# Reordering the first step of each attention pair: last-tile stacking, probability transposes, leftover value product and next pair's first projection, on ScalarE, VectorE and TensorE

A Trainium2 kernel in raw Bass, reviewed for correctness before it was run.

## The reference

~~~python
import numpy as np
import jax
import jax.numpy as jnp
def _softmax(x, axis=-1):
    return jax.nn.softmax(x, axis=axis)
def _gelu(x):
    return jax.nn.gelu(x, approximate=True)
def _silu(x):
    return jax.nn.silu(x)
def _sigmoid(x):
    return jax.nn.sigmoid(x)
def _layernorm(x, axis=-1, eps=1e-05):
    m = jnp.mean(x, axis=axis, keepdims=True)
    v = jnp.var(x, axis=axis, keepdims=True)
    return (x - m) / jnp.sqrt(v + eps)
def _scatter_add(tgt, idx, src, axis=0):
    return tgt.at[idx].add(src)
def _segment_sum(src, seg, n):
    return jax.ops.segment_sum(src, seg, n)
kernel_name = 'mk_prb_d1_jaxref_r4_57c1df'
def setup_inputs(seed: int=0):
    np.random.seed(seed)
    _w = jnp.asarray
    def _L0_attn_setup():
        import jax, jax.numpy as jnp
        import numpy as np
        HEADS = 16
        DIM_HEAD = 64
        B, T, C = (4, 512, 256)
        def apply_rope(x):
            d = x.shape[-1]
            seq_len = x.shape[1]
            inv_freq = 1.0 / 10000.0 ** (jnp.arange(0, d, 2, dtype=jnp.float32) / d)
            pos = jnp.arange(seq_len, dtype=jnp.float32)
            ang = pos[:, None] * inv_freq[None, :]
            sin = jnp.sin(ang)[None]
            cos = jnp.cos(ang)[None]
            x1, x2 = (x[..., 0::2], x[..., 1::2])
            rot = jnp.stack([x1 * cos - x2 * sin, x1 * sin + x2 * cos], axis=-1)
            return rot.reshape(x.shape)
        key = jax.random.key(seed)
        ks = jax.random.split(key, 6)
        inner = HEADS * DIM_HEAD
        w = 0.02
        return {'x': jax.random.normal(ks[0], (B, T, C), dtype=jnp.float32), 'Wq': jax.random.normal(ks[1], (C, inner), dtype=jnp.float32) * w, 'Wk': jax.random.normal(ks[2], (C, inner), dtype=jnp.float32) * w, 'Wv': jax.random.normal(ks[3], (C, inner), dtype=jnp.float32) * w, 'Wo': jax.random.normal(ks[4], (inner, C), dtype=jnp.float32) * w, 'bo': jnp.zeros((C,), dtype=jnp.float32)}
    _L0_attn_in = _L0_attn_setup()
    def _L0_ffn_setup():
        import jax, jax.numpy as jnp
        import numpy as np
        B, S, D, E, H, K = (64, 512, 256, 32, 1024, 8)
        key = jax.random.key(seed)
        k0, k1, k2, k3 = jax.random.split(key, 4)
        x = jax.random.normal(k0, (B, S, D), jnp.float32)
        gate_w = jax.random.normal(k1, (E, D), jnp.float32) * (1.0 / np.sqrt(D))
        gate_b = jnp.zeros((E,), jnp.float32)
        w1 = jax.random.normal(k2, (E, D + 1, H), jnp.float32) * (1.0 / np.sqrt(D + 1))
        w2 = jax.random.normal(k3, (E, H + 1, D), jnp.float32) * (1.0 / np.sqrt(H + 1))
        return {'x': x, 'gate_w': gate_w, 'gate_b': gate_b, 'w1': w1, 'w2': w2}
    _L0_ffn_in = _L0_ffn_setup()
    _d = {'L0_attn_x': _L0_attn_in['x'], 'L0_attn_Wq': _L0_attn_in['Wq'], 'L0_attn_Wk': _L0_attn_in['Wk'], 'L0_attn_Wv': _L0_attn_in['Wv'], 'L0_attn_Wo': _L0_attn_in['Wo'], 'L0_attn_bo': _L0_attn_in['bo'], 'L0_ffn_gate_w': _L0_ffn_in['gate_w'], 'L0_ffn_gate_b': _L0_ffn_in['gate_b'], 'L0_ffn_w1': _L0_ffn_in['w1'], 'L0_ffn_w2': _L0_ffn_in['w2']}
    _x0 = _d['L0_attn_x']
    _d['L0_attn_x'] = jax.random.normal(jax.random.fold_in(jax.random.key(seed), 1), (4, 1024, 256), dtype=_x0.dtype)
    del _x0
    return _d
def reference(L0_attn_x, L0_attn_Wq, L0_attn_Wk, L0_attn_Wv, L0_attn_Wo, L0_attn_bo, L0_ffn_gate_w, L0_ffn_gate_b, L0_ffn_w1, L0_ffn_w2):
    def _L0_attn_ref(x, Wq, Wk, Wv, Wo, bo):
        import jax, jax.numpy as jnp
        import numpy as np
        HEADS = 16
        DIM_HEAD = 64
        B, T, C = (4, 512, 256)
        def apply_rope(x):
            d = x.shape[-1]
            seq_len = x.shape[1]
            inv_freq = 1.0 / 10000.0 ** (jnp.arange(0, d, 2, dtype=jnp.float32) / d)
            pos = jnp.arange(seq_len, dtype=jnp.float32)
            ang = pos[:, None] * inv_freq[None, :]
            sin = jnp.sin(ang)[None]
            cos = jnp.cos(ang)[None]
            x1, x2 = (x[..., 0::2], x[..., 1::2])
            rot = jnp.stack([x1 * cos - x2 * sin, x1 * sin + x2 * cos], axis=-1)
            return rot.reshape(x.shape)
        b, t, c = x.shape
        h, d = (HEADS, DIM_HEAD)
        scale = d ** (-0.5)
        def split_heads(z):
            return z.reshape(b, t, h, d).transpose(0, 2, 1, 3).reshape(b * h, t, d)
        q = split_heads(x @ Wq)
        k = split_heads(x @ Wk)
        v = split_heads(x @ Wv)
        q = apply_rope(q)
        k = apply_rope(k)
        sim = jnp.einsum('bid,bjd->bij', q, k) * scale
        causal = jnp.tril(jnp.ones((t, t), dtype=bool))
        sim = jnp.where(causal[None], sim, -jnp.inf)
        attn = jax.nn.softmax(sim, axis=-1)
        out = jnp.einsum('bij,bjd->bid', attn, v)
        out = out.reshape(b, h, t, d).transpose(0, 2, 1, 3).reshape(b, t, h * d)
        return out @ Wo + bo
    def _L0_ffn_ref(x, gate_w, gate_b, w1, w2):
        import jax, jax.numpy as jnp
        import numpy as np
        B, S, D, E, H, K = (64, 512, 256, 32, 1024, 8)
        b, s, d = x.shape
        logits = jnp.einsum('bsd,ed->bse', x, gate_w) + gate_b
        probs = jax.nn.softmax(logits, axis=-2)
        vals_t, idx_t = jax.lax.top_k(probs.transpose(0, 2, 1), K)
        vals = vals_t.transpose(0, 2, 1)
        idx = idx_t.transpose(0, 2, 1)
        flat_idx = idx.reshape(b, K * E)
        tok = jnp.take_along_axis(x, flat_idx[:, :, None], axis=1)
        tok = tok.reshape(b, K, E, d)
        merged = jnp.einsum('bked,bke->bed', tok, vals)
        ones = jnp.ones(merged.shape[:-1] + (1,), merged.dtype)
        h = jnp.einsum('bei,eih->beh', jnp.concatenate([merged, ones], -1), w1)
        h = jax.nn.gelu(h, approximate=False)
        o = jnp.einsum('bej,ejo->beo', jnp.concatenate([h, ones], -1), w2)
        out_tok = jnp.einsum('beo,bke->bkeo', o, vals).reshape(b, K * E, d)
        out = jnp.zeros_like(x).at[jnp.arange(b)[:, None], flat_idx].add(out_tok)
        return out
    x = L0_attn_x
    xn = _layernorm(x, axis=-1)
    x = x + _L0_attn_ref(xn, L0_attn_Wq, L0_attn_Wk, L0_attn_Wv, L0_attn_Wo, L0_attn_bo) + _L0_ffn_ref(xn, L0_ffn_gate_w, L0_ffn_gate_b, L0_ffn_w1, L0_ffn_w2)
    return x
_drawn_inputs = setup_inputs
def setup_inputs(seed=0):
    import zlib
    import numpy as np
    out = dict(_drawn_inputs(seed))
    spreads = {'L0_attn_bo': (0.0, 0.1), 'L0_ffn_gate_b': (0.0, 0.1)}
    factors = {'L0_attn_Wq': 8.0, 'L0_attn_Wk': 8.0, 'L0_attn_Wv': 3.311, 'L0_attn_Wo': 3.303}
    for name, (base, spread) in spreads.items():
        noise = np.random.default_rng([zlib.crc32(name.encode()), seed]).standard_normal(out[name].shape)
        drawn = base * np.exp(spread * noise) if base else spread * noise
        out[name] = jnp.asarray(drawn.astype(out[name].dtype))
    for name, factor in factors.items():
        out[name] = (out[name] * factor).astype(out[name].dtype)
    return out
~~~

## The kernel before

This version passed the check below.

Parts that the change does not touch are left out, as marked.

~~~python
from contextlib import ExitStack
import concourse.bass as bass
from concourse import mybir
F32 = mybir.dt.float32
F32R = mybir.dt.float32r
BF16 = mybir.dt.bfloat16
ALU = mybir.AluOpType
ACT = mybir.ActivationFunctionType
AX_X = mybir.AxisListType.X
B, T, C = 4, 1024, 256
HEADS, DH = 16, 64
INNER = HEADS * DH
E, TOPK, HID = 32, 8, 1024
P128 = 128
NT = T // P128
KT = C // P128
PAIRS = HEADS // 2
QKV = 3 * P128
BANK = 512
SCALE = DH ** -0.5
EPS = 1e-5
MASKED = -1.0e30
USED = -3.0e38
Q4 = HID // 4
GE = 4
# ... lines 26 to 30 left out
def prepare_block(nc, x, wq, wk, wv, wo, gate_w, gate_b, xt_s, w_s, wo_s, logit_s, xn_s):
    with ExitStack() as ctx:
        def sb(name, shape, dt=F32):
            return ctx.enter_context(nc.sbuf_tensor(name, shape, dt))
        def ps(name, shape):
            return ctx.enter_context(nc.psum_tensor(name, shape, F32))
        def sem(name):
            return ctx.enter_context(nc.semaphore(name))
# ... lines 39 to 92 left out
        STAT = 9
        STORES = 4
# ... lines 95 to 134 left out
        def _(pool):
# ... lines 136 to 138 left out
            for n in range(3):
                for k in range(KT):
                    last = pool.tensor_scalar(whl[:, :, 0, k, n * P128:(n + 1) * P128],
                                              wraw[:, n, k, :].rearrange("p (r c) -> p r c", c=P128),
                                              SCALE if n == 0 else 1.0, 1.0, ALU.mult, ALU.mult)
                last.then_inc(w_hi, 1)
            pool.wait_ge(wo_loaded, 16)
            pool.tensor_copy(wohl[:, 0, :, :], woraw[:, :, :]).then_inc(wo_hi, 1)
        @block.vector
        def _(dve):
# ... lines 149 to 190 left out
            for n in range(3):
                dve.wait_ge(w_hi, n + 1)
                for k in range(KT):
                    last = dve.scalar_tensor_tensor(
                        whl[:, :, 1, k, n * P128:(n + 1) * P128], wraw[:, n, k, :].rearrange("p (r c) -> p r c", c=P128),
                        SCALE if n == 0 else 1.0, whl[:, :, 0, k, n * P128:(n + 1) * P128].bitcast(F32),
                        ALU.mult, ALU.subtract)
                last.then_inc(w_lo, 1)
            dve.wait_ge(wo_hi, 1)
            dve.tensor_tensor(wohl[:, 1, :, :], woraw[:, :, :], wohl[:, 0, :, :].bitcast(F32), ALU.subtract).then_inc(wo_lo, 1)
# ... lines 201 to 225 left out
def route_block(nc, logit_s, xn_s, wsp_s, mgt_s):
    with ExitStack() as ctx:
        def sb(name, shape, dt=F32):
            return ctx.enter_context(nc.sbuf_tensor(name, shape, dt))
        def ps(name, shape):
            return ctx.enter_context(nc.psum_tensor(name, shape, F32))
        def sem(name):
            return ctx.enter_context(nc.semaphore(name))
        ident = sb("r_ident", [P128, P128])
        L = sb("r_L", [P128, T])
# ... lines 236 to 238 left out
        W = sb("r_W", [P128, T])
        WT = sb("r_WT", [P128, NT, P128])
# ... lines 241 to 281 left out
        def _(dve):
            dve.wait_ge(l_loaded, 16)
            dve.max(top[:, :], L[:, :]).then_inc(dv, 1)
            dve.wait_ge(dv, 1)
            dve.tensor_scalar(nmax[:, :], top[:, 0:1], -1.0, None, ALU.mult).then_inc(dv, 1)
            dve.match_replace(out=Lr[:, :], in_to_replace=top[:, :], in_values=L[:, :], imm_value=USED).then_inc(dv, 1)
            dve.wait_ge(dv, 3)
# ... lines 289 to 315 left out
def attend_block(nc, x, bo, w1, w2, rot_cos, rot_sin, xt_s, w_s, wo_s, wsp_s, mgt_s, o_s, out):
    CH = [(i + 4) // 4 for i in range(NT)]
    CHUNKS = 2 * sum(CH)
    STEPS = 2 * NT
    def chunk0(i, h):
        return 2 * sum(CH[:i]) + h * CH[i]
    FULL = [(0, False, "turn", 0), (1, False, "layer2", 0), (2, False, "layer1", 0), (3, False, "turn", 1),
            (4, True, "layer2", 1), (4, False, "layer1", 1), (5, True, "turn", 2), (5, False, "layer2", 2),
            (6, True, "layer1", 2), (6, False, "layer1", 3), (7, True, "turn", 3), (7, False, "layer2", 3)]
    FINAL = [s for s in FULL if s[2] != "layer1"]
    def slots_of(G, final):
        return [(s, GE + G * len(FULL) + n) for n, s in enumerate(FINAL if final else FULL)]
    def slots_at(G, final, i, before):
        return [] if G is None else [(s[2], s[3], n) for s, n in slots_of(G, final) if s[0] == i and s[1] == before]
    def slot_count(G, final, kind, k):
        return [n + 1 for s, n in slots_of(G, final) if s[2] == kind and s[3] == k][0]
    with ExitStack() as ctx:
        def sb(name, shape, dt=F32):
            return ctx.enter_context(nc.sbuf_tensor(name, shape, dt))
        def ps(name, shape):
            return ctx.enter_context(nc.psum_tensor(name, shape, F32))
        def sem(name):
            return ctx.enter_context(nc.semaphore(name))
        with nc.sbuf_tensor("t_w1t", [P128, 2, KT, HID], F32) as w1t, nc.sbuf_tensor("t_w2t", [P128, 2, 4, 2, C], F32) as w2t:
# ... lines 340 to 352 left out
        QH = sb("t_QH", [P128, 2, T], F32R)
        QL = sb("t_QL", [P128, 2, T], F32R)
        KS = sb("t_KS", [P128, 2, 2, T], F32R)
        V = sb("t_V", [P128, 2, NT, P128])
# ... lines 357 to 366 left out
        PT = sb("t_PT", [P128, 2, 2, T])
        rT = sb("t_rT", [P128, P128])
        OT = sb("t_OT", [P128, PAIRS, T])
# ... lines 370 to 403 left out
        slot_done = sem("t_slot_done")
        slot_read = sem("t_slot_read")
        part_stored = sem("t_part_stored")
        x_loaded = [sem(f"t_x_loaded{i}") for i in range(2)]
        proj_done = sem("t_proj_done")
        rope_done = sem("t_rope_done")
        rk_done = sem("t_rk_done")
        kh_done = sem("t_kh_done")
        rot_done = sem("t_rot_done")
        stackT_done = sem("t_stackT_done")
        stack_hi = sem("t_stack_hi")
        stack_lo = sem("t_stack_lo")
        s_done = sem("t_s_done")
        max_done = sem("t_max_done")
# ... lines 418 to 431 left out
        LAST = B * PAIRS - 1
        def first_bank(t):
            return pS[t // 2 % 2][:, t % 2 * BANK:(t % 2 + 1) * BANK]
        def pairs(engine, attend):
            attend(0, 0, 0, first=True, group=0)
            with engine.Fori(0, PAIRS // 2 - 1) as g:
                attend(g * 2 + 1, g * 2 + 1, 1, group=g * 2 + 1)
                attend(g * 2 + 2, g * 2 + 2, 0, group=g * 2 + 2)
            attend(PAIRS - 1, PAIRS - 1, 1, crossing=0, group=PAIRS - 1, final=True)
            attend(PAIRS, 0, 0, yb=0)
            with engine.Fori(1, B - 1) as b:
# ... lines 443 to 447 left out
            with engine.Fori(0, PAIRS // 2 - 1) as g:
                attend((B - 1) * PAIRS + g * 2 + 1, g * 2 + 1, 1)
                attend((B - 1) * PAIRS + g * 2 + 2, g * 2 + 2, 0)
            attend(LAST, PAIRS - 1, 1, last=True)
        @block.sync
        def _(sp):
# ... lines 454 to 475 left out
            def next_xt(b, t):
                sp.wait_ge(proj_done, (b * PAIRS + PAIRS - 1) * NT + t + 1)
                load_xt(b + 1, t)
            def group_loads(G, final=False, after1=True, after2=True, tiles=False):
                def used(kind, k):
                    sp.wait_ge(slot_done, slot_count(G, final, kind, k))
                def take(*ts):
                    for t in ts if tiles else ():
                        next_xt(0, t)
                used("layer2", 0)
                load_w2(G * GE + 2, 0)
                take(0, 1)
# ... lines 488 to 490 left out
                take(2)
                used("layer2", 1)
                load_w2(G * GE + 3, 1)
                take(3)
# ... lines 495 to 497 left out
                take(4)
                used("layer2", 2)
                if after1:
                    load_w2((G + 1) * GE, 0)
                take(5)
                if after2:
# ... lines 504 to 506 left out
                    load_w1((G + 2) * GE + 1, 1)
                    sp.wait_ge(slot_read, slot_count(G, final, "layer1", 3))
                    load_b1(G + 2)
                take(6, 7)
                used("layer2", 3)
                if after1:
                    load_w2((G + 1) * GE + 1, 1)
                sp.wait_ge(slot_read, slot_count(G, final, "layer2", 3))
                for j in range(4):
                    sp.dma_start(o_s[:, j, bass.ds(G * GE, GE), :], part[32 * j:32 * j + B, :, :]).then_inc(part_stored, 16)
# ... lines 517 to 541 left out
            load_w1(GE + 1, 1)
            sp.wait_ge(slot_read, GE)
            load_b1(1)
            reload(0, 2, 0)
# ... lines 546 to 552 left out
            reload(6, 0, 0)
            group_loads(6, after2=False, tiles=True)
            reload(7, 1, 1)
            sp.wait_ge(slot_done, slot_count(6, False, "layer1", 3))
            sp.dma_start(wo[:, :, :, :].bitcast(F32), wo_s).then_inc(wo_loaded, 16)
            group_loads(7, final=True, after1=False, after2=False)
            with sp.Fori(1, B - 1) as b:
                with sp.Fori(0, PAIRS // 2 - 1) as g:
# ... lines 561 to 571 left out
        def _(pool):
# ... lines 573 to 582 left out
            pool.memset(mgT[:, :, :, E:], 0.0).then_inc(zeroed, 1)
            def rotate(TI, u):
                pool.wait_ge(rope_done, TI + 1)
                cq = rc[:, u, 0:P128].rearrange("p (h d) -> p h d", h=2)
                sq = rs[:, u, 0:P128].rearrange("p (h d) -> p h d", h=2)
# ... lines 588 to 590 left out
                pool.tensor_tensor(rq[:, u, :, 0, :], cq, sq, ALU.add)
                pool.wait_ge(rk_done, TI + 1)
                pool.tensor_tensor(rq[:, u, :, 1, :], cq, sq, ALU.add)
                pool.tensor_copy(kk[:, u, :, 0, :], rk[:, u, :, :]).then_inc(kh_done, 1)
                pool.wait_ge(kh_done, TI + 1)
                pool.tensor_tensor(kk[:, u, :, 1, :], rk[:, u, :, :], kk[:, u, :, 0, :].bitcast(F32), ALU.subtract).then_inc(rot_done, 1)
            def prologue():
# ... lines 598 to 607 left out
            def attend(P, p, par, first=False, last=False, group=None, final=False, crossing=None, yb=None):
                for t in range(NT):
                    if yb is not None:
                        input_and_bias(yb, t)
                    if not last:
                        TI = (P + 1) * NT + t
                        pool.wait_ge(stackT_done, TI - 1)
                        rotate(TI, t % 2)
            def tail():
                for t in range(NT):
# ... lines 618 to 624 left out
        def _(act):
            def exp(SI, i, h):
                s = (2 * i + h) % 2
                act.wait_ge(max_done, SI + 1)
                act.activation(Pr[:, s, 0:(i + 1) * P128], pS[s][:, 0:(i + 1) * P128], ACT.Exp, bias=nmax[:, s:s + 1],
                               accum_out=psum_row[:, i % 2, h:h + 1]).then_inc(exp_done, 1)
            def evac(P, i, h):
                for c in range(CH[i]):
# ... lines 633 to 635 left out
                    act.activation(PT[:, i % 2, h, lo:hi], pT[n % 2][:, 0:hi - lo], ACT.Copy).then_inc(evac_done, 1)
            def stack(TI, t, par):
                act.wait_ge(stackT_done, TI + 1)
                act.activation(KS[:, par, :, t * P128:(t + 1) * P128],
                               pP[:, 2 * P128:].rearrange("p (h n) -> p h n", h=2), ACT.Copy)
                act.activation(QH[:, :, t * P128:(t + 1) * P128],
                               pP[:, 0:2 * P128].rearrange("p (h n) -> p h n", h=2), ACT.Copy).then_inc(stack_hi, 1)
            def gelu(G):
                act.activation(g[:, :, :], hb[:, :, :], ACT.Gelu).then_inc(g_done, 1)
            def prologue():
                for t in range(NT - 1):
                    stack(t, t, 0)
                act.wait_ge(slot_read, GE)
                gelu(0)
                exp(0, 0, 0)
            def load_x(y, t):
                act.dma_start(xin[:, t % 2, :], x[y, t * P128:(t + 1) * P128, :]).then_inc(x_loaded[t % 2], 16)
            def start_output(y):
                for j in range(4):
                    act.dma_start(wsp[j * E:(j + 1) * E, :], wsp_s[y, :, :]).then_inc(moe_loaded, 16)
                act.dma_start(oe[:, :], o_s[y, :, :, :].rearrange("j e c -> (j e) c")).then_inc(moe_loaded, 16)
                load_x(y, 0)
                load_x(y, 1)
            def rounded(y, t):
                if t == NT - 1:
                    act.wait_ge(o_done, (y + 1) * PAIRS * NT)
                if t >= 2:
                    act.wait_ge(y_mm, y * NT + t - 1)
                act.activation(oh[:, t % 2, :, :], OT[:, :, t * P128:(t + 1) * P128], ACT.Copy).then_inc(oh_done, 1)
            def store(y, t):
                u = t % 2
                act.wait_ge(y_done, y * NT + t + 1)
                act.dma_start(out[y, t * P128:(t + 1) * P128, :], yt[:, u, :]).then_inc(y_stored[u], 16)
                if t + 2 < NT:
                    act.wait_ge(xb_done, y * NT + t + 1)
                    load_x(y, t + 2)
            def attend(P, p, par, first=False, last=False, group=None, final=False, crossing=None, yb=None):
                if yb is not None:
                    act.wait_ge(part_stored, PAIRS * 64)
                    start_output(yb)
                for i in range(NT):
                    exp(P * STEPS + 2 * i + 1, i, 1)
                    if not first or i >= 2:
                        act.wait_ge(pv_done, P * NT + i - 1)
                    evac(P, i, 0)
                    if yb is not None:
                        rounded(yb, i)
                    if i == 0:
                        stack(P * NT + NT - 1, NT - 1, par)
                    elif not last:
                        stack((P + 1) * NT + i - 1, i - 1, 1 - par)
                    if i + 1 < NT:
                        exp(P * STEPS + 2 * i + 2, i + 1, 0)
                    elif not last:
                        exp(P * STEPS + STEPS, 0, 0)
                    evac(P, i, 1)
                    if yb is not None and i > 0:
                        store(yb, i - 1)
                if yb is not None:
                    store(yb, NT - 1)
                if group is not None and not final:
                    act.wait_ge(slot_read, slot_count(group, False, "layer1", 3))
                    act.wait_ge(slot_done, slot_count(group, False, "turn", 3))
                    gelu(group + 1)
            def tail():
                act.wait_ge(o_done, B * PAIRS * NT)
                rounded(B - 1, 0)
                for t in range(NT):
                    if t + 1 < NT:
                        rounded(B - 1, t + 1)
                    store(B - 1, t)
            prologue()
            pairs(act, attend)
            start_output(B - 1)
            tail()
            for u in range(2):
                act.wait_ge(y_stored[u], B * NT // 2 * 16)
        @block.vector
        def _(dve):
            dve.wait_ge(table_loaded, 32)
            def rope(TI, t, par, bank):
                u = t % 2
                dve.wait_ge(proj_done, TI + 1)
                q2 = bank[:, 0:2 * P128]
                four = [P128, 4, DH]
                dve.tensor_tensor(rc[:, u, :].rearrange("p (g d) -> p g d", d=DH), q2.rearrange("p (g d) -> p g d", d=DH),
                                  cos[:, t, :].unsqueeze(1).to_broadcast(four), ALU.mult)
                for o in range(2):
                    dve.tensor_tensor(rs[:, u, :].rearrange("p (g d o) -> p g d o", d=DH // 2, o=2)[:, :, :, o],
                                      q2.rearrange("p (g d o) -> p g d o", d=DH // 2, o=2)[:, :, :, 1 - o],
                                      sin[:, t, o::2].unsqueeze(1).to_broadcast([P128, 4, DH // 2]), ALU.mult)
                dve.tensor_copy(V[:, par, t, :], bank[:, 2 * P128:QKV]).then_inc(rope_done, 1)
            def stack(TI, t, par):
                dve.wait_ge(stack_hi, TI + 1)
                dve.tensor_tensor(QL[:, :, t * P128:(t + 1) * P128], pP[:, 0:2 * P128].rearrange("p (h n) -> p h n", h=2),
                                  QH[:, :, t * P128:(t + 1) * P128].bitcast(F32), ALU.subtract).then_inc(stack_lo, 1)
            def row_max(SI, i, h):
                s = (2 * i + h) % 2
                dve.wait_ge(s_done, SI + 1)
                dve.tensor_reduce(nmax[:, s:s + 1], pS[s][:, 0:(i + 1) * P128], AX_X, ALU.max, negate=True).then_inc(max_done, 1)
            def reciprocals(OI, SI, i):
                dve.wait_ge(exp_done, SI + 1)
                dve.reciprocal(recip[:, i % 2, :], psum_row[:, i % 2, :]).then_inc(recip_done, 1)
            def replicate(OI, i):
                dve.wait_ge(recip_done, OI + 1)
                dve.tensor_scalar(rep[:, i % 2, :, :], recip[:, i % 2, :].unsqueeze(2).to_broadcast([P128, 2, DH]),
                                  1.0, None, ALU.mult).then_inc(rep_done, 1)
            def values(OI, p, i):
                dve.wait_ge(pv_done, OI + 1)
                dve.tensor_copy(rT[:, :], pO[:, P128:2 * P128]).then_inc(rt_copied, 1)
                dve.wait_ge(rt_copied, OI + 1)
                dve.tensor_tensor(OT[:, p, i * P128:(i + 1) * P128], pO[:, 0:P128], rT[:, :], ALU.mult).then_inc(o_done, 1)
            def merged(G):
                for k in range(GE):
                    copy = dve.tensor_copy(mT[:, k, :, 0:B], mgT[:, :, :, G * GE + k])
                copy.then_inc(mT_done, 1)
            def read_slot(G, kind, k, n, bank, more=True):
                dve.wait_ge(slot_done, n + 1)
                if kind == "layer1":
                    if k == 0:
                        dve.wait_ge(b1_loaded, (G + 1) * 64)
                    dve.tensor_tensor(hb[:, k, :], bank, b1[:, k, :], ALU.add).then_inc(slot_read, 1)
                elif kind == "turn":
                    dve.tensor_copy(hT[:, :, :].rearrange("p c m -> p (c m)"), bank).then_inc(slot_read, 1)
                else:
                    if k == 0:
                        dve.wait_ge(b2_loaded, (G + 1) * 16)
                        if more:
                            dve.wait_ge(part_stored, G * 64)
                    dve.tensor_tensor(part[:, k, :], bank, b2[:, k, :], ALU.add).then_inc(slot_read, 1)
            def read_slots(G, final, i, before, first):
                for kind, k, n in slots_at(G, final, i, before):
                    read_slot(G + 1 if kind == "layer1" else G, kind, k, n, pO[:, 2 * P128:], more=not first)
                    if kind == "layer1" and k == GE - 1:
                        merged(G + 2)
            def prologue():
# ... lines 772 to 774 left out
                for t in range(NT):
                    if t >= 2:
                        dve.wait_ge(rot_done, t - 1)
                    rope(t, t, 0, first_bank(t))
                    if t % 2 == 1:
                        read_slot(0, "layer1", t // 2, t // 2, pT[t // 2 % 2][:, 0:Q4])
                    if t >= 1:
                        stack(t - 1, t - 1, 0)
                merged(1)
                row_max(0, 0, 0)
            def rest(y, t):
                dve.wait_ge(oh_done, y * NT + t + 1)
                if t >= 2:
                    dve.wait_ge(y_mm, y * NT + t - 1)
                dve.tensor_tensor(ol[:, t % 2, :, :], OT[:, :, t * P128:(t + 1) * P128], oh[:, t % 2, :, :].bitcast(F32),
                                  ALU.subtract).then_inc(ol_done, 1)
            def output(y, t, bank):
                u = t % 2
                dve.wait_ge(y_mm, y * NT + t + 1)
                dve.wait_ge(xb_done, y * NT + t + 1)
                dve.wait_ge(y_stored[u], (y * (NT // 2) + t // 2) * 16)
                dve.tensor_tensor(yt[:, u, :], bank, xb[:, u, :], ALU.add).then_inc(y_done, 1)
            def attend(P, p, par, first=False, last=False, group=None, final=False, crossing=None, yb=None):
                for i in range(NT):
                    if i > 0:
                        read_slots(group, final, i - 1, False, first)
                        reciprocals(P * NT + i - 1, P * STEPS + 2 * i - 1, i - 1)
                    elif not first:
                        reciprocals(P * NT - 1, P * STEPS - 1, NT - 1)
                    row_max(P * STEPS + 2 * i + 1, i, 1)
                    if i > 0:
                        replicate(P * NT + i - 1, i - 1)
                    elif not first:
                        replicate(P * NT - 1, NT - 1)
                    read_slots(group, final, i, True, first)
                    if yb is not None and i > 0:
                        output(yb, i - 1, pO[:, 2 * P128:])
                    if i == 0 and not first:
                        values(P * NT - 1, PAIRS - 1 if yb is not None else p - 1, NT - 1)
                    if not last:
                        if not first or i >= 2:
                            dve.wait_ge(rot_done, (P + 1) * NT + i - 1)
                        rope((P + 1) * NT + i, i, 1 - par, pP)
                    if i > 0:
                        values(P * NT + i - 1, p, i - 1)
                    if yb is not None:
                        rest(yb, i)
                    if i + 1 < NT:
                        row_max(P * STEPS + 2 * i + 2, i + 1, 0)
                    elif not last:
                        row_max(P * STEPS + STEPS, 0, 0)
                    if i == 0:
                        stack(P * NT + NT - 1, NT - 1, par)
                    elif not last:
                        stack((P + 1) * NT + i - 1, i - 1, 1 - par)
                if yb is not None:
                    output(yb, NT - 1, pO[:, 2 * P128:])
                read_slots(group, final, NT - 1, False, first)
            def tail():
                reciprocals(LAST * NT + NT - 1, LAST * STEPS + STEPS - 1, NT - 1)
                replicate(LAST * NT + NT - 1, NT - 1)
                values(LAST * NT + NT - 1, PAIRS - 1, NT - 1)
                rest(B - 1, 0)
                for t in range(NT):
                    if t + 1 < NT:
                        rest(B - 1, t + 1)
                    output(B - 1, t, pT[t % 2][:, 0:C])
            prologue()
            pairs(dve, attend)
            tail()
        @block.tensor
        def _(pe):
            pe.wait_ge(const_made, 4)
            pe.wait_ge(identr_made, 2)
            def project(TI, t, par, bank):
                n = 0
                for k in range(KT):
                    for hx, hw in ((0, 0), (0, 1), (1, 0)):
                        mm = pe.matmul(bank[:, 0:QKV], xT[:, t, hx, k, :], w[:, par, hw, k, :],
                                       start=(n == 0), stop=(n == 3 * KT - 1))
                        n += 1
                mm.then_inc(proj_done, 1)
            def stack(TI, t, more):
                u = t % 2
                if more:
                    pe.wait_ge(rope_done, TI + 2)
                pe.wait_ge(rot_done, TI + 1)
                for h in range(2):
                    pe.transpose(pP[:, h * P128:(h + 1) * P128], rq[:, u, h, :, :].rearrange("p a d -> p (a d)"), ident[:, :])
                for h in range(2):
                    mm = pe.matmul(pP[:, (2 + h) * P128:(3 + h) * P128], kk[:, u, h, :, :].rearrange("p a d -> p (a d)"),
                                   identr[:, :], start=True, stop=True)
                mm.then_inc(stackT_done, 1)
            def scores(TI, SI, i, h, par, fresh):
                s = (2 * i + h) % 2
                pe.wait_ge(stack_lo, TI + 1)
                if not fresh:
                    pe.wait_ge(exp_done, SI - 1)
                width = (i + 1) * P128
                q = slice(i * P128, (i + 1) * P128)
                for c0 in range(0, width, BANK):
                    c1 = min(c0 + BANK, width)
                    diag = c1 == width
                    pe.matmul(pS[s][:, c0:c1], QH[:, h, q], KS[:, par, h, c0:c1], start=True, stop=False)
                    mm = pe.matmul(pS[s][:, c0:c1], QL[:, h, q], KS[:, par, h, c0:c1], start=False, stop=not diag)
                mm = pe.matmul(pS[s][:, width - P128:width], identb[:, :], maskb[:, :], start=False, stop=True)
                mm.then_inc(s_done, 1)
            def transposes(P, SI, i, h, lag):
                s = (2 * i + h) % 2
                pe.wait_ge(exp_done, SI + 1)
                for c in range(CH[i]):
                    n = chunk0(i, h) + c
# ... lines 887 to 891 left out
                    tr.then_inc(t_done, 1)
            def values(P, OI, i, par):
                pe.wait_ge(rep_done, OI + 1)
                pe.wait_ge(o_done, OI)
# ... lines 896 to 901 left out
                mm.then_inc(pv_done, 1)
            def slot(G, kind, k, n, bank, first=False):
                if not first:
                    pe.wait_ge(slot_read, n)
                if kind == "layer1":
                    pe.wait_ge(mT_done, G + 1)
                    pe.wait_ge(w1_loaded[k % 2], (G * (GE // 2) + k // 2 + 1) * 16)
                    for c in range(KT):
                        for j in range(4):
                            mm = pe.matmul(bank[32 * j:32 * j + 32, :], mT[:, k, c, :], w1t[:, k % 2, c, j * Q4:(j + 1) * Q4],
                                           start=(c == 0), stop=(c == KT - 1))
                elif kind == "turn":
                    pe.wait_ge(g_done, G + 1)
                    for c in range(2):
                        mm = pe.transpose(bank[:, c * P128:(c + 1) * P128], g[:, k, c::2], ident[:, :])
                else:
                    pe.wait_ge(w2_loaded[k % 2], (G * (GE // 2) + k // 2 + 1) * 16)
                    for c in range(2):
# ... lines 920 to 922 left out
                mm.then_inc(slot_done, 1)
            def slots(G, final, i, before, o_count, fresh=False):
                for kind, k, n in slots_at(G, final, i, before):
                    if not fresh:
                        pe.wait_ge(o_done, o_count)
                    slot(G + 1 if kind == "layer1" else G, kind, k, n, pO[:, 2 * P128:])
            def slots_over(G, final, i):
                if G is not None:
                    pe.wait_ge(slot_read, [n for s, n in slots_of(G, final) if s[0] < i or s[:2] == (i, True)][-1] + 1)
            def output(y, t, bank):
                u = t % 2
                pe.matmul(bank, wsp[:, t * P128:(t + 1) * P128], oe[:, :], start=True, stop=False)
                pe.wait_ge(ol_done, y * NT + t + 1)
                n = 0
                for k in range(PAIRS):
                    for o, hw in ((oh, 0), (oh, 1), (ol, 0)):
                        n += 1
                        mm = pe.matmul(bank, o[:, u, k, :], wo[:, hw, k, :], start=False, stop=(n == 3 * PAIRS))
                mm.then_inc(y_mm, 1)
            def prologue():
                pe.wait_ge(w_loaded[0], 16)
                for t in range(NT):
                    pe.wait_ge(xt_loaded[t], 16)
                    if t >= 4:
                        pe.wait_ge(rope_done, t - 3)
                    project(t, t, 0, first_bank(t))
                    if t >= 2:
                        if t >= 3:
                            pe.wait_ge(stack_lo, t - 2)
                        stack(t - 2, t - 2, False)
                    if t % 2 == 1:
                        slot(0, "layer1", t // 2, t // 2, pT[t // 2 % 2][:, 0:Q4], first=(t == 1))
                pe.wait_ge(slot_read, GE)
                pe.wait_ge(stack_lo, NT - 2)
                stack(NT - 2, NT - 2, False)
                pe.wait_ge(rope_done, NT)
                scores(0, 0, 0, 0, 0, True)
            def attend(P, p, par, first=False, last=False, group=None, final=False, crossing=None, yb=None):
                if not last:
                    pe.wait_ge(w_loaded[1 - par], 16 if first else (P + 2 + par) * 8)
                for i in range(NT):
                    SI = P * STEPS + 2 * i
                    scores(P * NT + i, SI + 1, i, 1, par, first and i == 0)
                    if not last:
                        TI = (P + 1) * NT + i
                        if crossing is not None:
                            pe.wait_ge(xt_loaded[i], (crossing + 2) * 16)
                        pe.wait_ge(stack_lo, TI - 1)
                        project(TI, i, 1 - par, pP)
                    slots(group, final, i, True, P * NT + i - 1)
                    transposes(P, SI, i, 0, not first)
                    if i > 0:
                        slots_over(group, final, i)
                        if yb is not None:
                            pe.wait_ge(y_done, yb * NT + i)
                        values(P, P * NT + i - 1, i - 1, par)
                    elif not first:
                        if group is not None:
                            pe.wait_ge(slot_read, slots_of(group, False)[0][1])
                        elif yb is not None:
                            pe.wait_ge(slot_read, slot_count(PAIRS - 1, True, "layer2", GE - 1))
                        values(P - 1, P * NT - 1, NT - 1, 1 - par)
                    if i + 1 < NT:
                        scores(P * NT + i + 1, SI + 2, i + 1, 0, par, False)
                    elif not last:
                        scores((P + 1) * NT, SI + 2, 0, 0, 1 - par, False)
                    if i == 0:
                        stack(P * NT + NT - 1, NT - 1, not last)
                    elif not last:
                        stack((P + 1) * NT + i - 1, i - 1, True)
                    transposes(P, SI + 1, i, 1, not first)
                    slots(group, final, i, False, P * NT + i, fresh=(first and i == 0))
                    if yb is not None:
                        if i == 0:
                            pe.wait_ge(wo_loaded, 16)
                            pe.wait_ge(moe_loaded, (yb + 1) * 80)
                        pe.wait_ge(o_done, P * NT + i)
                        output(yb, i, pO[:, 2 * P128:])
                if yb is not None:
                    pe.wait_ge(y_done, (yb + 1) * NT)
            def tail():
                values(LAST, LAST * NT + NT - 1, NT - 1, 1)
                pe.wait_ge(moe_loaded, B * 80)
                pe.wait_ge(evac_done, B * PAIRS * CHUNKS)
                for t in range(NT):
                    if t >= 2:
                        pe.wait_ge(y_done, (B - 1) * NT + t - 1)
                    output(B - 1, t, pT[t % 2][:, 0:C])
            prologue()
            pairs(pe, attend)
            tail()
def build(nc, x, wq, wk, wv, wo, bo, gate_w, gate_b, w1, w2, rot_cos, rot_sin, out):
    def dram(name, shape):
        return nc.dram_tensor(name, shape, F32, kind="Internal").ap()
    xt_s = dram("xt_s", (B, P128, 2, KT, T))
    xn_s = dram("xn_s", (B, P128, NT, C))
    w_s = dram("w_s", (PAIRS, P128, 2, KT, QKV))
    wo_s = dram("wo_s", (P128, 2, PAIRS, C))
    logit_s = dram("logit_s", (B, E, T))
    wsp_s = dram("wsp_s", (B, E, T))
    mgt_s = dram("mgt_s", (P128, KT, P128))
    o_s = dram("o_s", (B, 4, E, C))
    prepare_block(nc, x, wq, wk, wv, wo, gate_w, gate_b, xt_s, w_s, wo_s, logit_s, xn_s)
    route_block(nc, logit_s, xn_s, wsp_s, mgt_s)
    attend_block(nc, x, bo, w1, w2, rot_cos, rot_sin, xt_s, w_s, wo_s, wsp_s, mgt_s, o_s, out)
_INS = ["L0_attn_x", "L0_attn_Wq", "L0_attn_Wk", "L0_attn_Wv", "L0_attn_Wo", "L0_attn_bo",
        "L0_ffn_gate_w", "L0_ffn_gate_b", "L0_ffn_w1", "L0_ffn_w2"]
def rotation_tables():
    import numpy as np
    inv = (1.0 / 10000.0 ** (np.arange(0, DH, 2, dtype=np.float32) / np.float32(DH))).astype(np.float32)
    ang = (np.arange(T, dtype=np.float32)[:, None] * inv[None, :]).astype(np.float32)
    cos = np.repeat(np.cos(ang), 2, axis=1)
    sin = np.stack([-np.sin(ang), np.sin(ang)], axis=-1).reshape(T, DH)
    return np.ascontiguousarray(cos, dtype=np.float32), np.ascontiguousarray(sin, dtype=np.float32)
def kernel(**inputs):
# ... lines 1038 to 1040 left out
    from concourse.bass_utils import run_bass_kernel_spmd as _run
    nc = _bacc.Bacc("TRN2", target_bir_lowering=False, num_devices=1)
    cos, sin = rotation_tables()
    arrays, args = {}, []
    for name, a in [(n, inputs[n]) for n in _INS] + [("rot_cos", cos), ("rot_sin", sin)]:
        a = _np.ascontiguousarray(a)
        arrays[f"in_{name}"] = a
        args.append(nc.dram_tensor(f"in_{name}", a.shape, _mybir.dt.from_np(a.dtype), kind="ExternalInput").ap())
    args.append(nc.dram_tensor("out_0", (B, T, C), F32, kind="ExternalOutput").ap())
# ... lines 1050 to 1053 left out
~~~

## The change

At the start of each head pair, the last 128-token tile of rotated q and k still has to be transposed into the stacked operands. The change moves that work to the front of step 0 on all three engines. TensorE now runs the stack, the first transposes and the previous pair's leftover value product before it projects the next pair's first tile. The waits around the shared bank `pP` are adapted: the projection at step 0 waits for the full stack, and the projection at step 1 waits for the rope of tile 0. The aim is to have the stacked operands ready earlier and keep TensorE from stalling in the middle of the step.

~~~diff
--- before.py
+++ after.py
@@ -673,17 +673,17 @@
                 if yb is not None:
                     act.wait_ge(part_stored, PAIRS * 64)
                     start_output(yb)
                 for i in range(NT):
+                    if i == 0:
+                        stack(P * NT + NT - 1, NT - 1, par)
                     exp(P * STEPS + 2 * i + 1, i, 1)
                     if not first or i >= 2:
                         act.wait_ge(pv_done, P * NT + i - 1)
                     evac(P, i, 0)
                     if yb is not None:
                         rounded(yb, i)
-                    if i == 0:
-                        stack(P * NT + NT - 1, NT - 1, par)
-                    elif not last:
+                    if i > 0 and not last:
                         stack((P + 1) * NT + i - 1, i - 1, 1 - par)
                     if i + 1 < NT:
                         exp(P * STEPS + 2 * i + 2, i + 1, 0)
                     elif not last:
@@ -808,8 +808,10 @@
                         replicate(P * NT - 1, NT - 1)
                     read_slots(group, final, i, True, first)
                     if yb is not None and i > 0:
                         output(yb, i - 1, pO[:, 2 * P128:])
+                    if i == 0:
+                        stack(P * NT + NT - 1, NT - 1, par)
                     if i == 0 and not first:
                         values(P * NT - 1, PAIRS - 1 if yb is not None else p - 1, NT - 1)
                     if not last:
                         if not first or i >= 2:
@@ -822,11 +824,9 @@
                     if i + 1 < NT:
                         row_max(P * STEPS + 2 * i + 2, i + 1, 0)
                     elif not last:
                         row_max(P * STEPS + STEPS, 0, 0)
-                    if i == 0:
-                        stack(P * NT + NT - 1, NT - 1, par)
-                    elif not last:
+                    if i > 0 and not last:
                         stack((P + 1) * NT + i - 1, i - 1, 1 - par)
                 if yb is not None:
                     output(yb, NT - 1, pO[:, 2 * P128:])
                 read_slots(group, final, NT - 1, False, first)
@@ -962,34 +962,37 @@
                     pe.wait_ge(w_loaded[1 - par], 16 if first else (P + 2 + par) * 8)
                 for i in range(NT):
                     SI = P * STEPS + 2 * i
                     scores(P * NT + i, SI + 1, i, 1, par, first and i == 0)
+                    TI = (P + 1) * NT + i
+                    if i == 0:
+                        stack(P * NT + NT - 1, NT - 1, False)
+                        transposes(P, SI, i, 0, not first)
+                        if not first:
+                            if group is not None:
+                                pe.wait_ge(slot_read, slots_of(group, False)[0][1])
+                            elif yb is not None:
+                                pe.wait_ge(slot_read, slot_count(PAIRS - 1, True, "layer2", GE - 1))
+                            values(P - 1, P * NT - 1, NT - 1, 1 - par)
                     if not last:
-                        TI = (P + 1) * NT + i
                         if crossing is not None:
                             pe.wait_ge(xt_loaded[i], (crossing + 2) * 16)
-                        pe.wait_ge(stack_lo, TI - 1)
+                        pe.wait_ge(stack_lo, TI if i == 0 else TI - 1)
+                        if i == 1:
+                            pe.wait_ge(rope_done, TI)
                         project(TI, i, 1 - par, pP)
-                    slots(group, final, i, True, P * NT + i - 1)
-                    transposes(P, SI, i, 0, not first)
                     if i > 0:
+                        slots(group, final, i, True, P * NT + i - 1)
+                        transposes(P, SI, i, 0, True)
                         slots_over(group, final, i)
                         if yb is not None:
                             pe.wait_ge(y_done, yb * NT + i)
                         values(P, P * NT + i - 1, i - 1, par)
-                    elif not first:
-                        if group is not None:
-                            pe.wait_ge(slot_read, slots_of(group, False)[0][1])
-                        elif yb is not None:
-                            pe.wait_ge(slot_read, slot_count(PAIRS - 1, True, "layer2", GE - 1))
-                        values(P - 1, P * NT - 1, NT - 1, 1 - par)
                     if i + 1 < NT:
                         scores(P * NT + i + 1, SI + 2, i + 1, 0, par, False)
                     elif not last:
                         scores((P + 1) * NT, SI + 2, 0, 0, 1 - par, False)
-                    if i == 0:
-                        stack(P * NT + NT - 1, NT - 1, not last)
-                    elif not last:
+                    if i > 0 and not last:
                         stack((P + 1) * NT + i - 1, i - 1, True)
                     transposes(P, SI + 1, i, 1, not first)
                     slots(group, final, i, False, P * NT + i, fresh=(first and i == 0))
                     if yb is not None:
~~~

## The check

The check is the build for the chip, then a run in the instruction-level simulator with its race detector on. The run must end, and the outputs must be finite and agree with the reference within bounds. The ways it can end:

A. it passes
B. a data race: two accesses to the same memory (SBUF, PSUM or DRAM) that nothing orders, a PSUM bank conflict among them
C. a semaphore race: a wait that different increments can meet, or an increment or clear that is not ordered with a wait and can change what the wait sees
D. deadlock or hang: instructions wait on each other for ever, whether the build finds the cycle, the simulator stops, or the run times out
E. NaN or inf turns up in an output or on the way
F. wrong values: finite, but they differ from the reference by more than the check allows
G. a read of memory that was never written or still holds another tile's data, or an access out of bounds
H. the build refuses the kernel: no space, an operand or instruction that the hardware rules do not allow, or a check of the builder such as low-precision accumulation
I. the chip stops the program with an error

## The review, before the run

**Bank `pP` (least trusted).** TensorE writes `pP` in `project` and in `stack`. VectorE reads it in `rope`. ScalarE reads it in `stack` (KS, then QH), and VectorE reads it again in `stack` (QL), which raises `stack_lo`. Every new write must therefore follow the `stack_lo` of the previous stack.

In the old step 0, `pe.wait_ge(stack_lo, TI - 1)` with TI = (P+1)*8 demanded P*8+7 before the projection. The stack of tile P*8+7 came after that. For the last pair, which has no projection, the order came from `values`, which waits for `rep_done` P*8. VectorE raises that after its stack of P*8+6.

In the new step 0, TensorE runs `scores(...)` and then `stack(P * NT + NT - 1, NT - 1, False)`. The wait `stack_lo, TI if i == 0` comes only later. The main waits between TensorE's stack P*8+6 and its overwrite by stack P*8+7 are these:
- `transposes` for (7,1) waits for `exp_done` P*16. That covers exp index P*16-1, which ScalarE runs before its stack of P*8+6. By the double-buffering, its evacuation wait should reach only (7,0), also earlier.
- `slots` at (7, False) waits for `o_done` P*8-1. VectorE raises it in `values`, ahead of `row_max` and the stack of P*8+6.
- `w_loaded` comes from the previous pair's reload and says nothing of this stack.
- `scores` waits for `stack_lo` P*8+1 and `exp_done` P*16. Neither reaches P*8+7.
- `stack` itself waits for `rot_done` P*8+8. GpSimd's rotation needs `rope_done` P*8+8 and `stackT_done` P*8+6. VectorE does that rope before its stack of P*8+6.

Nothing orders the reads by ScalarE and VectorE before the new TensorE write. It shows at P = 0. After stack 6, the prologue waits for `rope_done` 8, then `scores` waits for `stack_lo` 1, and attend 0 reaches stack 7 with only `rot_done` 8. The required value is `stack_lo` 7. VectorE runs rope 7 before stack 6, so the rotation of tile 7 can finish while stack 6 is still being read.

All accesses hit one bank across all partitions. The Trainium skill's PSUM page says a TensorE write beside a ScalarE or VectorE access to the same bank and quadrant is a collision. Pairs that follow a `yb` pair escape through the closing `y_done` wait, but ordinary pairs do not.

**Other uses of `pP`: safe.** Projection 0 waits for `stack_lo` (P+1)*8, after both readers. Projection 1 now directly follows projection 0, and `rope_done` TI = (P+1)*8+1 covers that rope. The rope of P*8+7 is covered by the earlier `more=True` wait.

**Order and hangs: safe.** ScalarE's stack needs `stackT_done` (P+1)*8, which TensorE raises before asking for anything new. VectorE's stack needs only `stack_hi`. VectorE then waits for `pv_done` P*8, and TensorE's `values` now precedes the projection. The `rep_done` it needs comes from the replicate ahead of VectorE's stack. No cycle appears, including in the first and last pairs.

**Counts: safe.** Each of `stackT_done`, `stack_hi` and `stack_lo` still rises once per tile in tile order.

**QH, QL, KS: safe.** Column block 7 of QH and QL was last read by the previous pair's scores, which precede this stack in TensorE order. KS and V alternate with `par`. The rope into V still follows `pv_done`.

**Slots: safe.** `FULL` has no (0, True) entry, so skipping `slots` at step 0 loses nothing. `transposes(..., True)` at i > 0 in the first pair starts at chunk 2, where a lag wait is due anyway.

**Shapes and numerics: safe.** No operand, dtype or arithmetic changes. Wrong values could come only from the `pP` overwrite.

Chances: A 4, B 88, C 1, D 3, E 0.5, F 2, G 0.5, H 0.5, I 0.5.

Forecast: B

## The result

The version failed with a data race.

~~~text
PsumBankConflict: PSUM bank conflict (core 0): PE WRITE(t_pP) and the earlier Activation READ(t_pP) both use PSUM bank 7, partitions 0-31, and nothing orders them: the earlier instruction is Activation instruction #39 and engine PE is only synchronized with Activation instructions through #37. Two engines may not access one 2048-byte PSUM bank within the same 32-partition quadrant at the same time, reads included and whether or not their bytes overlap (here partitions 0-127 on Activation and 0-127 on PE): the bank is one single-ported RAM per partition and the hardware does not arbitrate. On trn2 the NEFF runs to completion and NRT reports TRAINIUM_NC_ERROR_TYPE_PSUM_COLLISION (NRT_EXEC_COMPLETED_WITH_ERR, code 1004), a colliding read can return corrupted data and a colliding Activation or DVE write is mostly dropped; measured for every pairing of a PE write, an Activation read or write and a DVE read or write in one block, clean across quadrants and across banks. Order the two with a semaphore wait, or put them on different banks. (neuron-cc's scheduler fences such pairs, in a pass concourse does not run; Tile serializes the accesses to each PSUM bank.)
Prior Instruction I-2266 : ACT Activation out=[dt.float32r@t_QH_set+768:[[2048, 128], [1024, 2], [1, 128]]] in=[dt.float32@t_pP_set:[[512, 128], [1, 256]], 0, 1, 0] func=ActivationFunctionType.Copy  update:S[t_stack_hi]++1
Current Instruction I-8153 :  PE Matmult wait:S[t_rot_done]>=8 out=[dt.float32@t_pP_set:[[512, 128], [1, 128]]] in=[dt.float32@t_ident_set:[[128, 128], [1, 128]], dt.float32@t_rq_set+256:[[512, 128], [1, 128]]] start_tensor_calc=True stop_tensor_calc=True is_transpose=True tile_size=(128, 128) tile_position=(0, 0) 
~~~

## The repair

A later version passed the same check. Against the failing version:

~~~diff
--- before.py
+++ after.py
@@ -959,18 +959,19 @@
                 scores(0, 0, 0, 0, 0, True)
             def attend(P, p, par, first=False, last=False, group=None, final=False, crossing=None, yb=None):
                 if not last:
                     pe.wait_ge(w_loaded[1 - par], 16 if first else (P + 2 + par) * 8)
                 for i in range(NT):
                     SI = P * STEPS + 2 * i
                     scores(P * NT + i, SI + 1, i, 1, par, first and i == 0)
                     TI = (P + 1) * NT + i
                     if i == 0:
+                        pe.wait_ge(stack_lo, P * NT + NT - 1)
                         stack(P * NT + NT - 1, NT - 1, False)
                         transposes(P, SI, i, 0, not first)
                         if not first:
                             if group is not None:
                                 pe.wait_ge(slot_read, slots_of(group, False)[0][1])
                             elif yb is not None:
                                 pe.wait_ge(slot_read, slot_count(PAIRS - 1, True, "layer2", GE - 1))
                             values(P - 1, P * NT - 1, NT - 1, 1 - par)
                     if not last:
~~~

## Why

**Fault.** The bank `pP` is shared by `project`, by TensorE's `stack`, and by the ScalarE and VectorE `stack` steps and VectorE's `rope`, which read it. A TensorE write may start only after the previous stack has been read. That point is marked by `stack_lo`, which VectorE raises after waiting for `stack_hi` from ScalarE.

In the old step 0, TensorE ran `pe.wait_ge(stack_lo, TI - 1)` before the projection, and the stack came later still. With P = 0 and i = 0, TI is 8, so the wait asked for 7, which means tile 6 had been read. The change moves `stack(P * NT + NT - 1, NT - 1, False)` ahead of that wait. It also raises the wait to `TI if i == 0`, which is 8. That value protects the projection from tile 7's own readers, but it now stands after the write that needed 7.

**The tool's two instructions.** Both can be placed in the first pair.

- The TensorE write waits for `S[t_rot_done]>=8`. `stack` waits for `rot_done` at TI + 1, so TI is 7. Its source offset 256 in `rq` is half u = 1, which fits tile 7, and its output is the first 128 columns of `pP`.
- The ScalarE read writes `t_QH_set+768`. 768 is 6 × 128, so this is the QH copy of tile 6, which raises `stack_hi`.

**What TensorE had waited for.** The prologue does `pe.wait_ge(stack_lo, NT - 2)`, which is 6, so tile 5's reads are done. It then writes tile 6 into `pP`, waits for `rope_done` 8 and runs the first `scores`. Attend 0 adds `w_loaded` 16, `stack_lo` 1 in `scores`, and `rot_done` 8 in `stack`.

VectorE runs the rope of tile 7 before it stacks tile 6, so neither `rope_done` 8 nor the shown inputs of `rot_done` 8 imply that tile 6 was read. The message's "only synchronized with Activation instructions through #37" agrees with this, if #38 and #39 are tile 6's KS and QH copies.

The old order had further guards here, such as this one. `transposes` waits for `exp_done`, and ScalarE runs its first `exp` after stacking tile 6. In the new order `transposes` follows the stack, so that guard also comes too late.

**Repair.** `pe.wait_ge(stack_lo, P * NT + NT - 1)` is placed directly before the moved `stack`. At P = 0 it asks for 7.

- VectorE raises the seventh `stack_lo` with its QL read of tile 6.
- That read waits for `stack_hi` 7, which comes from ScalarE's QH copy. The KS copy precedes it in ScalarE's order.

So the one wait covers both ScalarE reads and the VectorE read. It holds back the write itself, so it is a cure and does not merely silence the check. It adds no cycle: tile P*8+6 is stacked by TensorE before this point, and its readers need nothing that TensorE does later. The version with this line passed.

The moves on ScalarE and VectorE, the `rope_done` wait at i = 1, and `TI if i == 0 else TI - 1` all stay in the passing version. They are not the cause.

**Not settled.** The report stops at the first pair. By the waits shown, VectorE's QL read of tile 6 was unordered too, and ordinary later pairs had the same gap; no report shows either. Some lines, such as GpSimd's prologue, are left out. How close in time the two accesses came, and what the new wait costs, is not shown.

## On a chip

It can do harm on a chip if the two accesses overlap: the Trainium skill's PSUM page says a TensorE write beside a ScalarE read of one bank and quadrant raises `PSUM_COLLISION` (status 1004) and the reader mostly gets wrong data. By the code, a write that merely lands early would also put tile 7's columns where tile 6's QH copy, and VectorE's QL subtraction, expect tile 6. Whether the timing on a chip would let them meet is not shown.

## The review in hindsight

The review named the fault, the place and the letter. The deciding step was to list waits that TensorE passes between the stack of tile P*8+6 and that of P*8+7, and to ask of each one how far it reaches on ScalarE and VectorE.

It then put numbers to the first pair: "attend 0 reaches stack 7 with only `rot_done` 8. The required value is `stack_lo` 7." The tool reported that pair, those tiles and that wait, and the repair adds exactly that value. It also saw why `rot_done` gives no cover: "VectorE runs rope 7 before stack 6".

Its statement that ordinary later pairs are exposed as well follows from the waits shown, but the report, which stops at the first pair, neither confirms nor refutes it. The review hedged the one step there that rested on omitted evacuation lines. No real flaw is visible in the argument that led to the forecast.

## What to carry to other kernels

When a write to a shared PSUM bank is moved ahead of another step, look for the wait that used to precede it, including waits inside the steps it now overtakes. For each writer of the bank, work out the semaphore value that proves the previous contents were read by every engine, and check with real numbers that this wait stands before the write, on the first trip and on later ones. A wait on the producer of the new operands, such as `rot_done` here, need not say anything about the readers of the old contents.
